# A change to a kernel

A Trainium2 kernel in Tile. Each change is traced through the code before it is run; then its result is given, and at the end why.

## The inputs

From the reference program:

~~~python
kernel_name = 'mk_seq_postln_d1_jaxref_r4_21fde0'
_drawn_inputs = setup_inputs
def setup_inputs(seed: int=0):
    np.random.seed(seed)
    _w = jnp.asarray
    def _L0_attn_setup():
        import jax, jax.numpy as jnp
        import numpy as np
        D_MODEL = 512
        NUM_HEADS = 16
        HEAD_DIM = D_MODEL // NUM_HEADS
        def _rotary(x, head_dim):
            T = x.shape[-2]
            pos = jnp.arange(T, dtype=jnp.float32)[:, None]
            dim = jnp.arange(head_dim // 2, dtype=jnp.float32)[None, :]
            angle = pos * (1.0 / jnp.power(10000.0, 2.0 * dim / head_dim))
            cos = jnp.cos(angle)
            sin = jnp.sin(angle)
            x1 = x[..., :head_dim // 2]
            x2 = x[..., head_dim // 2:]
            return jnp.concatenate([x1 * cos - x2 * sin, x2 * cos + x1 * sin], axis=-1)
        key = jax.random.key(seed)
        ks = jax.random.split(key, 9)
        B, T, D, H, HD = (2, 512, D_MODEL, NUM_HEADS, HEAD_DIM)
        s = 1.0 / np.sqrt(D)
        return {'x': jax.random.normal(ks[0], (B, T, D), jnp.float32), 'Wq': jax.random.normal(ks[1], (D, D), jnp.float32) * s, 'bq': jnp.zeros((D,), jnp.float32), 'Wk': jax.random.normal(ks[2], (D, HD), jnp.float32) * s, 'bk': jnp.zeros((HD,), jnp.float32), 'Wv': jax.random.normal(ks[3], (D, HD), jnp.float32) * s, 'bv': jnp.zeros((HD,), jnp.float32), 'Wo': jax.random.normal(ks[4], (D, D), jnp.float32) * s, 'bo': jnp.zeros((D,), jnp.float32)}
    _L0_attn_in = _L0_attn_setup()
    def _L0_ffn_setup():
        import jax, jax.numpy as jnp
        import numpy as np
        EPS = 1e-08
        def _quantize(w):
            gamma = jnp.mean(jnp.abs(w))
            return jnp.clip(jnp.round(w / (gamma + EPS)), -1.0, 1.0)
        def _bitlinear(x, w):
            return jnp.matmul(x, _quantize(w).T)
        key = jax.random.key(seed)
        k1, k2, k3, k4 = jax.random.split(key, 4)
        d, h = (512, 1408)
        x = jax.random.normal(k1, (4, 512, d), dtype=jnp.float32)
        w1 = jax.random.normal(k2, (h, d), dtype=jnp.float32)
        w2 = jax.random.normal(k3, (h, d), dtype=jnp.float32)
        w3 = jax.random.normal(k4, (d, h), dtype=jnp.float32)
        return {'x': x, 'w1': w1, 'w2': w2, 'w3': w3}
    _L0_ffn_in = _L0_ffn_setup()
    _d = {'L0_attn_x': _L0_attn_in['x'], 'L0_attn_Wq': _L0_attn_in['Wq'], 'L0_attn_bq': _L0_attn_in['bq'], 'L0_attn_Wk': _L0_attn_in['Wk'], 'L0_attn_bk': _L0_attn_in['bk'], 'L0_attn_Wv': _L0_attn_in['Wv'], 'L0_attn_bv': _L0_attn_in['bv'], 'L0_attn_Wo': _L0_attn_in['Wo'], 'L0_attn_bo': _L0_attn_in['bo'], 'L0_ffn_w1': _L0_ffn_in['w1'], 'L0_ffn_w2': _L0_ffn_in['w2'], 'L0_ffn_w3': _L0_ffn_in['w3']}
    _x0 = _d['L0_attn_x']
    _d['L0_attn_x'] = jax.random.normal(jax.random.fold_in(jax.random.key(seed), 1), (4, 512, 512), dtype=_x0.dtype)
    del _x0
    return _d
def setup_inputs(seed=0):
    import zlib
    import numpy as np
    out = dict(_drawn_inputs(seed))
    spreads = {'L0_attn_bq': (0.0, 0.553),
     'L0_attn_bk': (0.0, 0.764),
     'L0_attn_bv': (0.0, 0.1),
     'L0_attn_bo': (0.0, 0.1)}
    factors = {}
    for name, (base, spread) in spreads.items():
        noise = np.random.default_rng([zlib.crc32(name.encode()), seed]).standard_normal(out[name].shape)
        drawn = base * np.exp(spread * noise) if base else spread * noise
        out[name] = jnp.asarray(drawn.astype(out[name].dtype))
    for name, factor in factors.items():
        out[name] = (out[name] * factor).astype(out[name].dtype)
    return out
~~~

## The kernel

This version passes the check below.

~~~python
from contextlib import ExitStack
import concourse.bass as bass
import concourse.tile as tile
from concourse import mybir
from concourse.bass import ts
from concourse.masks import make_identity
from concourse._compat import with_exitstack
F32 = mybir.dt.float32
F32R = mybir.dt.float32r
BF16 = mybir.dt.bfloat16
I32 = mybir.dt.int32
AF = mybir.ActivationFunctionType
ALU = mybir.AluOpType
AX = mybir.AxisListType
PSUM = bass.MemoryType.PSUM
DRAM = bass.MemoryType.DRAM
P = 128
HD = 32
HALF = HD // 2
LN_EPS = 1e-5
Q_EPS = 1e-8
@with_exitstack
def postln_block(
    ctx: ExitStack,
    tc: tile.TileContext,
    x: bass.AP,
    xT: bass.AP,
    wq: bass.AP,
    bq: bass.AP,
    wkv: bass.AP,
    bkv: bass.AP,
    wo: bass.AP,
    bo: bass.AP,
    wf: bass.AP,
    cos: bass.AP,
    sin: bass.AP,
    out: bass.AP,
):
    nc = tc.nc
    B, T, D = x.shape
    NC = D // P
    NT = T // P
    NF = wf.shape[1]
    NG = P // HD
    SCALE = 1.0 / float(HD) ** 0.5
    W = 512
    WARM = 24
    const = ctx.enter_context(tc.tile_pool(name="const", bufs=1))
    small = ctx.enter_context(tc.tile_pool(name="small", bufs=2))
    work = ctx.enter_context(tc.tile_pool(name="work", bufs=2))
    xp = ctx.enter_context(tc.tile_pool(name="xp", bufs=8))
    hp = ctx.enter_context(tc.tile_pool(name="hp", bufs=8))
    wp = ctx.enter_context(tc.tile_pool(name="wp", bufs=4))
    esp = ctx.enter_context(tc.tile_pool(name="esp", bufs=6))
    dram = ctx.enter_context(tc.tile_pool(name="dram", bufs=1, space=DRAM))
    ps_sc = ctx.enter_context(tc.tile_pool(name="ps_sc", bufs=2, space=PSUM))
    ps_acc = ctx.enter_context(tc.tile_pool(name="ps_acc", bufs=1, space=PSUM))
    ps_mm = ctx.enter_context(tc.tile_pool(name="ps_mm", bufs=2, space=PSUM))
    pin = tc.keep_in_program_order
    def mm(out, lhsT, rhs, start, stop):
        tc.keep_in_program_order(nc.tensor.matmul(out, lhsT=lhsT, rhs=rhs, start=start, stop=stop))
    def move(out, in_):
        pin(nc.sync.dma_start(out=out, in_=in_))
    def transpose(out, in_, identity):
        tc.keep_in_program_order(nc.tensor.transpose(out, in_, identity))
    ident = const.tile([P, P], F32, name="ident")
    make_identity(nc, ident)
    ones = const.tile([P, P], F32, name="ones")
    nc.gpsimd.memset(ones, 1.0)
    ones_r = const.tile([P, P], F32R, name="ones_r")
    nc.gpsimd.memset(ones_r.bitcast(F32), 1.0)
    one_i = const.tile([P, NT], I32, name="one_i")
    nc.gpsimd.memset(one_i, 1)
    wkv_sb = const.tile([P, NC, P], F32, name="wkv_sb")
    wq_sb = const.tile([P, NC, NC, P], F32, name="wq_sb")
    wo_sb = const.tile([P, NC, D], F32, name="wo_sb")
    bq_sb = const.tile([P, NC], F32, name="bq_sb")
    bkv_sb = const.tile([P, 1], F32, name="bkv_sb")
    bo_sb = const.tile([P, D], F32, name="bo_sb")
    cos_sb = const.tile([P, T], F32, name="cos_sb")
    sin_sb = const.tile([P, T], F32, name="sin_sb")
    class Batch:
        def __init__(self):
            self.transposed = -1
            self.negm, self.mx, self.ctxT, self.qT, self.xT = {}, {}, {}, [], []
    batches = [Batch() for _ in range(B)]
    chunks = iter([(b, c) for b in range(B) for c in range(NC)])
    def load_xT(n):
        for _ in range(n):
            b, c = next(chunks, (None, None))
            if b is not None:
                batches[b].xT.append(work.tile([P, T], F32, tag="xT", name="xT", bufs=6))
                move(batches[b].xT[c], xT[b, :, c, :])
    move(wkv_sb, wkv)
    load_xT(NC)
    move(wq_sb[:, 0], wq[:, 0])
    move(bkv_sb, bkv)
    move(bq_sb, bq)
    move(cos_sb, cos)
    move(sin_sb, sin)
    for c in range(1, NC):
        move(wq_sb[:, c], wq[:, c])
    load_xT(2)
    warm = ps_mm.tile([P, P], F32, tag="mm", name="warm")
    for _ in range(WARM):
        mm(warm, ones, ones, True, True)
    kept = [[dram.tile([P, W], F32R, name=f"w{m}_{f}") for f in range(NF)] for m in range(3)]
    def quantized():
        order = ((0, False), (1, False), (0, True), (2, False), (1, True), (2, True))
        jobs = [(m, last, f) for m, last in order for f in range(NF)]
        raws, part, hi = {}, {}, {}
        def load(k):
            if k < len(jobs):
                m, _, f = jobs[k]
                raws[k] = wp.tile([P, W], F32, tag="wd", name="raw", bufs=5)
                nc.gpsimd.dma_start(out=raws[k], in_=wf[m, f])
        AHEAD = 3
        for k in range(AHEAD):
            load(k)
        for k, (m, last, f) in enumerate(jobs):
            load(k + AHEAD)
            raw = raws.pop(k)
            if not last:
                if f == 0:
                    part[m] = small.tile([P, NF], F32, tag="part", name="part", bufs=3)
                junk = work.tile([P, W], BF16, tag="th", name="junk")
                pin(nc.scalar.activation(junk, raw, AF.Abs, accum_out=part[m][:, f : f + 1]))
            else:
                if f == 0:
                    row = small.tile([P, 1], F32, tag="row", name="row")
                    nc.vector.tensor_reduce(row, part[m], AX.X, ALU.add)
                    pg = ps_mm.tile([P, 1], F32, tag="mm", name="pg")
                    mm(pg, ones, row, True, True)
                    gamma = small.tile([P, 1], F32, tag="gamma", name="gamma")
                    nc.vector.tensor_scalar(gamma, pg, 1.0 / (NF * W * P), Q_EPS, ALU.mult, ALU.add)
                    hi[m] = small.tile([P, 1], F32, tag="hi", name="hi")
                    nc.vector.tensor_scalar(hi[m], gamma, 0.5, None, ALU.mult)
                sgn = work.tile([P, W], BF16, tag="th", name="sgn")
                pin(nc.scalar.activation(sgn, raw, AF.Sign, bias=hi[m]))
                q = wp.tile([P, W], F32R, tag="wg", name="q")
                pin(nc.vector.scalar_tensor_tensor(q, raw, hi[m], sgn, ALU.is_gt, ALU.min))
                nc.gpsimd.dma_start(out=kept[m][f].bitcast(F32), in_=q.bitcast(F32))
            yield
    swap = [(i + HALF) % HD for i in range(HD)]
    def rotated(outs, src, bias, r, n, pool):
        w = work.tile([P, T], F32, tag="rot_b", name="w")
        a = work.tile([P, T], F32, tag="rot_c", name="a", bufs=1)
        if pool:
            nc.gpsimd.tensor_tensor(a[0:n], r[0:n], cos_sb[0:n], ALU.mult)
        else:
            nc.vector.scalar_tensor_tensor(a[0:n], src[0:n], bias[0:n], cos_sb[0:n], ALU.add, ALU.mult)
        nc.vector.stream_shuffle(w[0:n], r[0:n], swap)
        nc.vector.tensor_tensor(w[0:n], w[0:n], sin_sb[0:n], ALU.mult)
        for out, rows in outs:
            nc.vector.tensor_tensor(out, a[rows], w[rows], ALU.add)
    def project_in(b):
        s = batches[b]
        n = P - HD
        pk = ps_mm.tile([P, T], F32, tag="mm", name="pk")
        for c in range(NC):
            mm(pk, wkv_sb[:, c, :], s.xT[c], c == 0, c == NC - 1)
            if c == 1:
                yield -1.8
        kv = work.tile([P, T], F32, tag="rot_a", name="kv")
        nc.scalar.activation(kv, pk, AF.Identity, bias=bkv_sb)
        s.kT = work.tile([P, T], F32, tag="kT", name="kT", bufs=3)
        rotated(
            [(s.kT[0:n], slice(0, n)), (s.kT[n:P], slice(0, HD))], pk, bkv_sb, kv, n, b == 0
        )
        yield 1.8
        s.qT = []
        for c in range(NC):
            while 2 * NC + 2 <= b * NC + c and now - NT * (b * NC + c - 2 * NC - 2) < NT:
                yield 0
            pq = ps_mm.tile([P, T], F32, tag="mm", name="pq")
            for d in range(NC):
                mm(pq, wq_sb[:, c, d, :], s.xT[d], d == 0, d == NC - 1)
                if d == 1:
                    yield -1.8
            r = work.tile([P, T], F32, tag="rot_a", name="r")
            nc.scalar.activation(r, pq, AF.Identity, bias=bq_sb[:, c : c + 1])
            s.qT.append(work.tile([P, T], F32, tag="qT", name="qT", bufs=10))
            rotated(
                [(s.qT[c], slice(0, P))], pq, bq_sb[:, c : c + 1], r, P, b == 0
            )
            if c == 0:
                pv = ps_mm.tile([P, NT, HD], F32, tag="mm", name="pv")
                for t in range(NT):
                    transpose(pv[:, t, :], kv[n:P, ts(t, P)], ident[n:P, n:P])
                s.v = work.tile([P, NT, HD], F32, tag="v", name="v", bufs=3)
                nc.scalar.copy(s.v, pv)
            yield 1.8
        load_xT(NC)
    def maxima(b, c, t):
        s = batches[b]
        if t == 0:
            s.mx[c] = small.tile([P, NG, NT], F32, tag="mx", name="mx")
        for j in range(2):
            ps = ps_sc.tile([P, 2, T], F32, tag="sc", name="ps")
            for i in range(2):
                rows = ts(2 * j + i, HD)
                mm(ps[:, i, :], s.qT[c][rows, ts(t, P)], s.kT[rows, :], True, True)
            with tc.high_priority():
                nc.vector.tensor_reduce(s.mx[c][:, 2 * j : 2 * j + 2, t], ps, AX.X, ALU.max)
    def spread(b, c):
        s = batches[b]
        pm = ps_mm.tile([NG * NT, P], F32, tag="mm", name="pm")
        transpose(pm, s.mx[c].rearrange("p i t -> p (i t)"), ident)
        m = small.tile([NG * NT, 2, P], F32R, tag="m", name="m")
        mH, mL = m[:, 0, :], m[:, 1, :]
        nc.scalar.mul(mH, pm, -1.0)
        nc.vector.scalar_tensor_tensor(mL, pm, -1.0, mH.bitcast(F32), ALU.mult, ALU.subtract)
        s.negm[c] = work.tile([P, T], F32R, tag="negm", name="negm", bufs=3)
        yield
        rows = dram.tile([2, NG, T], F32, tag="rows", name="rows", bufs=3)
        move(rows.rearrange("n i (t k) -> (i t) n k", k=P), m.bitcast(F32))
        yield
        for n in range(2):
            move(s.negm[c].bitcast(F32).rearrange("(i r) k -> i r k", r=HD)[:, n], rows[n])
        yield
    def scores(b, c, t):
        s = batches[b]
        pss = []
        for j in range(2):
            ps = ps_sc.tile([P, 2, T], F32, tag="sc", name="ps")
            pss.append(ps)
            for i in range(2):
                rows = ts(2 * j + i, HD)
                mm(ps[:, i, :], s.kT[rows, ts(t, P)], s.qT[c][rows, :], True, False)
        for j, ps in enumerate(pss):
            for i in range(2):
                rows = slice(HD * (2 * j + i), HD * (2 * j + i) + 2)
                mm(ps[:, i, :], ones_r[rows, :], s.negm[c][rows, :], False, True)
        es = []
        for j, ps in enumerate(pss):
            e = esp.tile([P, 2, T], F32, tag="es", name="es")
            with tc.high_priority():
                nc.scalar.activation(e, ps, AF.Exp, scale=SCALE)
            es.append(e)
        if b > 0:
            if t == 0:
                s.first = es
            elif t == 1:
                s.total = [work.tile([P, 2, T], F32, tag=f"total{j}", name="total", bufs=1) for j in range(2)]
                for j in range(2):
                    nc.gpsimd.tensor_tensor(s.total[j], s.first[j], es[j], ALU.add)
            else:
                for j in range(2):
                    nc.gpsimd.tensor_tensor(s.total[j], s.total[j], es[j], ALU.add)
        return es
    def columns(out, left, right, start, stop):
        for i in range(NG):
            mm(out[ts(i, HD), :], left, right[i // 2][:, i % 2, :], start, stop)
    def weigh(b, c, t, es):
        s = batches[b]
        if t == 0:
            s.acc = ps_acc.tile([P, T], F32, tag="acc", name="acc")
            s.ctxT[c] = work.tile([P, T], F32, tag="ctxT", name="ctxT", bufs=6)
        columns(s.acc, s.v[:, t, :], es, t == 0, t == NT - 1)
        if b == 0:
            if t == 0:
                s.den = ps_acc.tile([P, T], F32, tag="den", name="den")
            columns(s.den, ones[:, 0:HD], es, t == 0, t == NT - 1)
        if t == NT - 1:
            nc.scalar.copy(s.ctxT[c], s.acc)
    def normalize(b, c):
        s = batches[b]
        if b > 0:
            s.den = ps_acc.tile([P, T], F32, tag="den", name="den")
            columns(s.den, ones[:, 0:HD], s.total, True, True)
        sums = work.tile([P, T], F32, tag="sums", name="sums", bufs=1)
        nc.scalar.copy(sums, s.den)
        yield
        flat = [dram.tile([NG, T], F32, tag=f"flat{i}", name="flat", bufs=3) for i in range(2)]
        move(flat[0], sums.rearrange("(i r) k -> i r k", r=HD)[:, 0])
        yield
        few = small.tile([P, NG * T // P], F32, tag="few", name="few")
        move(few, flat[0].rearrange("i (r j) -> (i r) j", r=HD))
        yield
        pin(nc.vector.reciprocal(few, few))
        move(flat[1].rearrange("i (r j) -> (i r) j", r=HD), few)
        yield
        rden = work.tile([P, T], F32, tag="rden", name="rden", bufs=1)
        for i in range(NG):
            move(rden[ts(i, HD), :], flat[1][i].partition_broadcast(HD))
        yield
        pin(nc.gpsimd.tensor_tensor(s.ctxT[c], s.ctxT[c], rden, ALU.mult))
        yield
    def layernorm(hs, mv):
        n = len(hs)
        v, y, a, shift = (
            small.tile([P, NT], F32, tag=f"ln{k}", name="ln")[:, 0:n] for k in range(4)
        )
        half = small.tile([P, NT], I32, tag="half", name="half")[:, 0:n]
        nc.vector.tensor_scalar(v, mv[:, :, 1], LN_EPS, None, ALU.add)
        nc.vector.tensor_tensor(half, v.bitcast(I32), one_i[:, 0:n], ALU.logical_shift_right)
        nc.vector.tensor_scalar(y.bitcast(I32), half, -1.0, float(0x5F3759DF), ALU.mult, ALU.add)
        for _ in range(3):
            nc.vector.tensor_tensor(a, y, y, ALU.mult)
            nc.vector.scalar_tensor_tensor(a, a, -0.5, v, ALU.mult, ALU.mult)
            nc.vector.scalar_tensor_tensor(y, a, 1.5, y, ALU.add, ALU.mult)
        nc.vector.scalar_tensor_tensor(shift, mv[:, :, 0], -1.0, y, ALU.mult, ALU.mult)
        for t, h in enumerate(hs):
            nc.scalar.activation(h, h, AF.Identity, bias=shift[:, t : t + 1], scale=y[:, t : t + 1])
    def stats(h, mv, t):
        st = small.tile([P, 6], F32, tag="st", name="st", bufs=4)
        nc.vector.bn_stats(st, h)
        nc.vector.bn_aggr(mv[:, t, :], st)
    def load_x(b):
        batches[b].x = []
        for t in range(NT):
            xt = xp.tile([P, D], F32, tag="x", name="xt")
            move(xt, x[b, ts(t, P), :])
            nc.gpsimd.tensor_tensor(xt, xt, bo_sb, ALU.add)
            batches[b].x.append(xt)
        yield
    def split(head, tail, whole):
        nc.scalar.copy(head, whole)
        nc.vector.tensor_tensor(tail, whole, head.bitcast(F32), ALU.subtract)
    def load_weight(m, f):
        tag, bufs = ("wd", 5) if m == 2 else ("wg", 4)
        w = wp.tile([P, W], F32R, tag=tag, name=tag, bufs=bufs)
        move(w.bitcast(F32), kept[m][f].bitcast(F32))
        return w
    def project_out(b):
        s = batches[b]
        s.transposed = 0
        mv = small.tile([P, NT, 2], F32, tag="mv", name="mv")
        for t in range(NT):
            po = ps_mm.tile([P, D], F32, tag="mm", name="po")
            for c in range(NC):
                mm(po, s.ctxT[c][:, ts(t, P)], wo_sb[:, c, :], c == 0, c == NC - 1)
                if c == 1:
                    yield -1.8
            nc.vector.tensor_tensor(s.x[t], s.x[t], po, ALU.add)
            stats(s.x[t], mv, t)
            if t == NT - 1:
                layernorm(s.x, mv)
                ready = slot + 3
            yield 1.8
        while slot < ready or (b and not batches[b - 1].y_done):
            yield 0
        s.y = [work.tile([P, NC, T], F32R, tag=f"y{i}", name=f"y{i}", bufs=1) for i in range(2)]
        s.y_done = False
        for t in range(NT):
            pt = ps_mm.tile([P, NC, P], F32, tag="mm", name="pt")
            for c in range(NC):
                transpose(pt[:, c, :], s.x[t][:, ts(c, P)], ident)
            split(s.y[0][:, :, ts(t, P)], s.y[1][:, :, ts(t, P)], pt)
            s.transposed = t + 1
            yield 0.9
        s.w = [load_weight(m, 0) for m in range(2)] + [load_weight(0, 1)]
        fill.add(feed_forward(b))
    def feed_forward(b):
        s = batches[b]
        mv = small.tile([P, NT, 2], F32, tag="mv2", name="mv2")
        after = [(m, f) for f in range(NF) for m in range(2)][3:]
        parts = [range(f, min(f + 4, NF)) for f in range(0, NF, 4)]
        w3 = [[] for _ in parts]
        th = {}
        def product(k, m):
            w = s.w.pop(0).rearrange("p (c m) -> p c m", c=NC)
            if after:
                s.w.append(load_weight(*after.pop(0)))
            if len(w3[k]) < len(parts[k]):
                w3[k].append(load_weight(2, parts[k][len(w3[k])]))
            g = ps_mm.tile([P, T], F32, tag="mm", name="gu")
            for c in range(NC):
                for i, part in enumerate(s.y):
                    mm(g, w[:, c, :], part[:, c, :], c == 0 and i == 0, c == NC - 1 and i == 1)
            return g
        def gate(k, f):
            th[f] = work.tile([P, T], F32, tag="th", name="th")
            nc.scalar.activation(th[f], product(k, 0), AF.Tanh, scale=0.5)
        for k, fs in enumerate(parts):
            h = []
            for f in fs:
                if f not in th:
                    gate(k, f)
                    yield 1.9
                up = product(k, 1)
                hw = work.tile([P, T], F32, tag="hw", name="hw")
                nc.vector.scalar_tensor_tensor(hw, th[f], 1.0, up, ALU.add, ALU.mult)
                h.append([hp.tile([P, T], F32R, tag="h", name=f"h{i}") for i in range(2)])
                split(*h[-1], hw)
                s.y_done = f == NF - 1
                yield 1.9
            if fs[-1] + 1 < NF:
                gate(k + 1, fs[-1] + 1)
                yield 1.9
            for t in range(NT):
                while fs[-1] + 1 == NF and b + 1 < B and 0 <= batches[b + 1].transposed <= t:
                    yield 0
                po = ps_mm.tile([P, D], F32, tag="mm", name="po")
                for n, w in enumerate(w3[k]):
                    for i in range(2):
                        mm(
                            po,
                            h[n][i][:, ts(t, P)],
                            w,
                            n == 0 and i == 0,
                            n == len(fs) - 1 and i == 1,
                        )
                nc.vector.scalar_tensor_tensor(s.x[t], po, 0.5, s.x[t], ALU.mult, ALU.add)
                if fs[-1] + 1 == NF:
                    stats(s.x[t], mv, t)
                    if b + 1 == B:
                        layernorm(s.x[t : t + 1], mv[:, t : t + 1, :])
                        late.append((slot + 1, store(b, t)))
                    elif t == NT - 1:
                        layernorm(s.x, mv)
                yield 0.24 * 2 * len(fs)
        if b + 1 < B:
            for t in range(NT):
                late.append((slot + 2, store(b, t)))
    def store(b, t):
        move(out[b, ts(t, P), :], batches[b].x[t])
        yield
    class Fill:
        def __init__(self):
            self.gens, self.urgent, self.due, self.turn, self.open = [], [], 0.0, True, None
        def add(self, gen):
            self.gens.append(gen)
        def next_of(self, gens):
            while gens:
                length = next(gens[0], None)
                if length is not None:
                    self.open = gens if length < 0 else None
                    return abs(length)
                gens.pop(0)
            return None
        def one(self):
            if self.open is not None:
                return self.next_of(self.open)
            kinds = (self.urgent, self.gens) if self.turn else (self.gens, self.urgent)
            for gens in kinds:
                length = self.next_of(gens)
                if length:
                    self.turn = gens is self.gens
                    return length
            return 0
        def draw(self, us):
            self.due += us
            least = us > 0
            while least or self.due > 0.9:
                least = False
                length = self.one()
                if not length:
                    self.due = 0.0
                    break
                self.due -= length
    fill = Fill()
    weights = quantized()
    def quantize(n):
        for _ in range(n):
            next(weights, None)
    steps = [(b, c, t) for b in range(B) for c in range(NC) for t in range(NT)]
    LEAD = 6
    PER = NC * NT
    late = []
    slot = 0
    now = -1
    def next_slot(us):
        nonlocal slot
        slot += 1
        fill.draw(us)
        for entry in list(late):
            if slot >= entry[0] and next(entry[1], "end") == "end":
                late.remove(entry)
    def find_maxima(n):
        if n >= len(steps):
            return
        b, c, t = steps[n]
        while len(batches[b].qT) <= c:
            fill.one()
        maxima(b, c, t)
        if t == NT - 1:
            late.append((slot + (1 if now < 0 else 2), spread(b, c)))
    def feed(b):
        fill.urgent.append(project_out(b))
        yield
    fill.add(project_in(0))
    while not batches[0].qT:
        fill.one()
    for b in range(1, B):
        fill.add(project_in(b))
    for n in range(LEAD):
        find_maxima(n)
        quantize(2)
        next_slot(3.0)
        if n == 0:
            move(wo_sb, wo.rearrange("(c p) m -> p c m", p=P))
            move(bo_sb, bo.partition_broadcast(P))
    last = None
    for n, (b, c, t) in enumerate(steps):
        now = n
        pace = (1.8, 4.0, 4.8, 4.6)[b]
        es = scores(b, c, t)
        if last is not None:
            weigh(*last)
        last = (b, c, t, es)
        if t == NT - 1:
            begin = slot + (4 if b else 3)
            late.append((begin, normalize(b, c)))
            if c == NC - 1:
                late.append((begin + 6, feed(b)))
                late.append((slot + 4, load_x(b)))
        next_slot(0.4 * pace if b else 0)
        find_maxima(n + LEAD)
        quantize(4)
        next_slot(0.6 * pace if b else pace)
    weigh(*last)
    while late:
        next_slot(3.0)
    while fill.gens or fill.urgent or late:
        next_slot(4.0)
def kernel(
    L0_attn_x, L0_attn_Wq, L0_attn_bq, L0_attn_Wk, L0_attn_bk, L0_attn_Wv, L0_attn_bv,
    L0_attn_Wo, L0_attn_bo, L0_ffn_w1, L0_ffn_w2, L0_ffn_w3,
):
    import numpy as np
    import concourse.bacc as bacc
    from concourse.bass_utils import run_bass_kernel_spmd
    f32 = np.float32
    B, T, D = L0_attn_x.shape
    F = L0_ffn_w1.shape[0]
    NC, NF = D // P, F // P
    pos = np.arange(T, dtype=f32)[:, None]
    dim = np.arange(HALF, dtype=f32)[None, :]
    angle = pos * (f32(1.0) / np.power(f32(10000.0), f32(2.0) * dim / f32(HD)))
    c, s = np.cos(angle).T, np.sin(angle).T
    cos = np.tile(np.concatenate([c, c]), (P // HD, 1))
    sin = np.tile(np.concatenate([-s, s]), (P // HD, 1))
    def tiles(w):
        return np.asarray(w).reshape(NF, P, NC, P).transpose(0, 3, 2, 1).reshape(NF, P, D)
    wk, wv = np.asarray(L0_attn_Wk), np.asarray(L0_attn_Wv)
    bk, bv = np.asarray(L0_attn_bk), np.asarray(L0_attn_bv)
    ins = {
        "x": L0_attn_x,
        "xT": np.asarray(L0_attn_x).reshape(B, T, NC, P).transpose(0, 3, 2, 1),
        "wq": np.asarray(L0_attn_Wq).reshape(NC, P, NC, P).transpose(1, 2, 0, 3),
        "bq": np.asarray(L0_attn_bq).reshape(-1, P).T,
        "wkv": np.concatenate([wk, wk, wk, wv], axis=1).reshape(NC, P, P).transpose(1, 0, 2),
        "bkv": np.concatenate([bk, bk, bk, bv])[:, None],
        "wo": L0_attn_Wo,
        "bo": L0_attn_bo,
        "wf": np.stack(
            [tiles(L0_ffn_w1), tiles(L0_ffn_w2), np.asarray(L0_ffn_w3).T.reshape(NF, P, D)]
        ),
        "cos": cos,
        "sin": sin,
    }
    nc = bacc.Bacc("TRN2", target_bir_lowering=False, num_devices=1)
    arrays, args = {}, []
    for name, a in ins.items():
        a = np.ascontiguousarray(a)
        arrays[f"in_{name}"] = a
        args.append(
            nc.dram_tensor(f"in_{name}", a.shape, mybir.dt.from_np(a.dtype), kind="ExternalInput").ap()
        )
    args.append(nc.dram_tensor("out_0", L0_attn_x.shape, F32, kind="ExternalOutput").ap())
    with tile.TileContext(nc) as tc:
        postln_block(tc, *args)
    r = run_bass_kernel_spmd(nc, [arrays], core_ids=[0])
    return r.results[0]["out_0"]
~~~

## The check

Each version is built for the chip and then run in the instruction-level simulator with its race detector on. The run must end, and the outputs must be finite and agree with the reference within bounds. A version can fail by a data race, a semaphore race, a deadlock, NaN or inf, wrong values, a read of memory that it has not written, or a refusal by the build. The simulator fills memory that was never written with NaN and refuses most reads of bytes that still belong to an earlier tile. Tile gives a tile its slot at its first write; tiles of one tag take their slots in the order in which the code first writes them, while other ready work may be reordered; a deadlock over slots is found when the kernel is built. The race detector takes semaphore waits and drains, with what follows from them, as order. Queue order serves between TensorE's matmuls and transposes, except in the row-tile case below; on another engine it does not order a compute instruction's write after an earlier compute instruction's read, whatever the distance. It also counts as data races, when nothing orders them, two engines on one PSUM bank and 32-partition quadrant, reads included; two matmuls from different row tiles of one tiling mode into one bank and quadrant; and two Pool instructions in which different Q7 cores both read or both write the same 16 partitions, the cores being counted from each operand's start partition. A wait on an engine's compute instruction covers its earlier compute instructions. Most reads of SBUF or PSUM bytes last written under another tensor's name are refused, padding included.

## Change 1, to the kernel above

~~~diff
--- before.py
+++ after.py
@@ -71,18 +71,20 @@
     nc.gpsimd.memset(ones_r.bitcast(F32), 1.0)
     one_i = const.tile([P, NT], I32, name="one_i")
     nc.gpsimd.memset(one_i, 1)
-    wkv_sb = const.tile([P, NC, P], F32, name="wkv_sb")
-    wq_sb = const.tile([P, NC, NC, P], F32, name="wq_sb")
+    wkv_sb = hp.tile([P, NC, P], F32, tag="h", name="wkv_sb")
+    wq_sb = [hp.tile([P, NC, P], F32, tag="h", name="wq_sb") for _ in range(NC)]
+    cos_sb = hp.tile([P, T], F32, tag="h", name="cos_sb")
+    sin_sb = hp.tile([P, T], F32, tag="h", name="sin_sb")
     wo_sb = const.tile([P, NC, D], F32, name="wo_sb")
     bq_sb = const.tile([P, NC], F32, name="bq_sb")
     bkv_sb = const.tile([P, 1], F32, name="bkv_sb")
     bo_sb = const.tile([P, D], F32, name="bo_sb")
-    cos_sb = const.tile([P, T], F32, name="cos_sb")
-    sin_sb = const.tile([P, T], F32, name="sin_sb")
     class Batch:
         def __init__(self):
             self.transposed = -1
-            self.negm, self.mx, self.ctxT, self.qT, self.xT = {}, {}, {}, [], []
+            self.negm, self.mx, self.ctxT, self.xT = {}, {}, {}, []
+            self.qd, self.q = {}, {}
+            self.done = 0
     batches = [Batch() for _ in range(B)]
     chunks = iter([(b, c) for b in range(B) for c in range(NC)])
     def load_xT(n):
@@ -93,13 +95,13 @@
                 move(batches[b].xT[c], xT[b, :, c, :])
     move(wkv_sb, wkv)
     load_xT(NC)
-    move(wq_sb[:, 0], wq[:, 0])
+    move(wq_sb[0], wq[:, 0])
     move(bkv_sb, bkv)
     move(bq_sb, bq)
     move(cos_sb, cos)
     move(sin_sb, sin)
     for c in range(1, NC):
-        move(wq_sb[:, c], wq[:, c])
+        move(wq_sb[c], wq[:, c])
     load_xT(2)
     warm = ps_mm.tile([P, P], F32, tag="mm", name="warm")
     for _ in range(WARM):
@@ -142,6 +144,9 @@
                 nc.gpsimd.dma_start(out=kept[m][f].bitcast(F32), in_=q.bitcast(F32))
             yield
     swap = [(i + HALF) % HD for i in range(HD)]
+    def halves(head, tail, whole):
+        nc.scalar.copy(head, whole)
+        nc.gpsimd.tensor_tensor(tail, whole, head.bitcast(F32), ALU.subtract)
     def rotated(outs, src, bias, r, n, pool):
         w = work.tile([P, T], F32, tag="rot_b", name="w")
         a = work.tile([P, T], F32, tag="rot_c", name="a", bufs=1)
@@ -156,52 +161,72 @@
     def project_in(b):
         s = batches[b]
         n = P - HD
+        while now < NC * NT * (b - 2):
+            yield 0
         pk = ps_mm.tile([P, T], F32, tag="mm", name="pk")
         for c in range(NC):
             mm(pk, wkv_sb[:, c, :], s.xT[c], c == 0, c == NC - 1)
-            if c == 1:
-                yield -1.8
         kv = work.tile([P, T], F32, tag="rot_a", name="kv")
         nc.scalar.activation(kv, pk, AF.Identity, bias=bkv_sb)
         s.kT = work.tile([P, T], F32, tag="kT", name="kT", bufs=3)
         rotated(
             [(s.kT[0:n], slice(0, n)), (s.kT[n:P], slice(0, HD))], pk, bkv_sb, kv, n, b == 0
         )
-        yield 1.8
-        s.qT = []
+        s.kr = work.tile([P, T], F32R, tag="kr", name="kr", bufs=3)
+        nc.scalar.copy(s.kr, s.kT)
+        low = slice(P // 2, P)
+        nc.gpsimd.tensor_tensor(s.kr[low], s.kT[low], s.kr[low].bitcast(F32), ALU.subtract)
+        yield 3.6
         for c in range(NC):
-            while 2 * NC + 2 <= b * NC + c and now - NT * (b * NC + c - 2 * NC - 2) < NT:
-                yield 0
             pq = ps_mm.tile([P, T], F32, tag="mm", name="pq")
             for d in range(NC):
-                mm(pq, wq_sb[:, c, d, :], s.xT[d], d == 0, d == NC - 1)
-                if d == 1:
-                    yield -1.8
+                mm(pq, wq_sb[c][:, d, :], s.xT[d], d == 0, d == NC - 1)
             r = work.tile([P, T], F32, tag="rot_a", name="r")
             nc.scalar.activation(r, pq, AF.Identity, bias=bq_sb[:, c : c + 1])
-            s.qT.append(work.tile([P, T], F32, tag="qT", name="qT", bufs=10))
-            rotated(
-                [(s.qT[c], slice(0, P))], pq, bq_sb[:, c : c + 1], r, P, b == 0
-            )
+            q = work.tile([P, T], F32, tag="q", name="q")
+            rotated([(q, slice(0, P))], pq, bq_sb[:, c : c + 1], r, P, b == 0)
+            q2 = work.tile([P, 2, T], F32R, tag="q2", name="q2")
+            halves(q2[:, 0, :], q2[:, 1, :], q)
+            s.done = c + 1
+            late.append((slot + 3, store_q(b, c, q, q2)))
             if c == 0:
                 pv = ps_mm.tile([P, NT, HD], F32, tag="mm", name="pv")
                 for t in range(NT):
                     transpose(pv[:, t, :], kv[n:P, ts(t, P)], ident[n:P, n:P])
                 s.v = work.tile([P, NT, HD], F32, tag="v", name="v", bufs=3)
                 nc.scalar.copy(s.v, pv)
-            yield 1.8
+            yield 3.6
         load_xT(NC)
-    def maxima(b, c, t):
-        s = batches[b]
-        if t == 0:
+    def store_q(b, c, q, q2):
+        whole = dram.tile([P, T], F32, tag="qw", name="qw", bufs=B * NC)
+        parts = dram.tile([NG, 2, HD, T], F32R, tag="qp", name="qp", bufs=B * NC)
+        move(whole, q)
+        for i in range(NG):
+            move(
+                parts[i].rearrange("n r t -> r n t").bitcast(F32), q2[ts(i, HD)].bitcast(F32)
+            )
+        batches[b].qd[c] = (whole, parts)
+        yield
+    def load_q(b, c):
+        q = batches[b].q[c] = work.tile([P, T], F32, tag="qT", name="qT", bufs=3)
+        move(q, batches[b].qd[c][0])
+    def load_head(b, c, i):
+        q = work.tile([P, T], F32R, tag="qr", name="qr", bufs=5)
+        for n in range(2):
+            move(
+                q[ts(n, P // 2)].bitcast(F32),
+                batches[b].qd[c][1][i].rearrange("n r t -> (n r) t").bitcast(F32),
+            )
+        return q
+    def maximum(b, c, i, t, q, own):
+        s = batches[b]
+        if i == 0 and t == 0:
             s.mx[c] = small.tile([P, NG, NT], F32, tag="mx", name="mx")
-        for j in range(2):
-            ps = ps_sc.tile([P, 2, T], F32, tag="sc", name="ps")
-            for i in range(2):
-                rows = ts(2 * j + i, HD)
-                mm(ps[:, i, :], s.qT[c][rows, ts(t, P)], s.kT[rows, :], True, True)
-            with tc.high_priority():
-                nc.vector.tensor_reduce(s.mx[c][:, 2 * j : 2 * j + 2, t], ps, AX.X, ALU.max)
+        pool, tag = (ps_acc, "den") if own else (ps_mm, "mm")
+        ps = pool.tile([P, T], F32, tag=tag, name="pmax")
+        mm(ps, q[:, ts(t, P)], s.kr, True, True)
+        with tc.high_priority():
+            nc.vector.tensor_reduce(s.mx[c][:, i, t : t + 1], ps, AX.X, ALU.max)
     def spread(b, c):
         s = batches[b]
         pm = ps_mm.tile([NG * NT, P], F32, tag="mm", name="pm")
@@ -226,7 +251,7 @@
             pss.append(ps)
             for i in range(2):
                 rows = ts(2 * j + i, HD)
-                mm(ps[:, i, :], s.kT[rows, ts(t, P)], s.qT[c][rows, :], True, False)
+                mm(ps[:, i, :], s.kT[rows, ts(t, P)], s.q[c][rows, :], True, False)
         for j, ps in enumerate(pss):
             for i in range(2):
                 rows = slice(HD * (2 * j + i), HD * (2 * j + i) + 2)
@@ -257,12 +282,13 @@
             s.acc = ps_acc.tile([P, T], F32, tag="acc", name="acc")
             s.ctxT[c] = work.tile([P, T], F32, tag="ctxT", name="ctxT", bufs=6)
         columns(s.acc, s.v[:, t, :], es, t == 0, t == NT - 1)
-        if b == 0:
-            if t == 0:
-                s.den = ps_acc.tile([P, T], F32, tag="den", name="den")
-            columns(s.den, ones[:, 0:HD], es, t == 0, t == NT - 1)
         if t == NT - 1:
             nc.scalar.copy(s.ctxT[c], s.acc)
+    def count(b, c, t, es):
+        s = batches[b]
+        if t == 0:
+            s.den = ps_acc.tile([P, T], F32, tag="den", name="den")
+        columns(s.den, ones[:, 0:HD], es, t == 0, t == NT - 1)
     def normalize(b, c):
         s = batches[b]
         if b > 0:
@@ -330,14 +356,12 @@
             po = ps_mm.tile([P, D], F32, tag="mm", name="po")
             for c in range(NC):
                 mm(po, s.ctxT[c][:, ts(t, P)], wo_sb[:, c, :], c == 0, c == NC - 1)
-                if c == 1:
-                    yield -1.8
             nc.vector.tensor_tensor(s.x[t], s.x[t], po, ALU.add)
             stats(s.x[t], mv, t)
             if t == NT - 1:
                 layernorm(s.x, mv)
                 ready = slot + 3
-            yield 1.8
+            yield 3.6
         while slot < ready or (b and not batches[b - 1].y_done):
             yield 0
         s.y = [work.tile([P, NC, T], F32R, tag=f"y{i}", name=f"y{i}", bufs=1) for i in range(2)]
@@ -418,20 +442,17 @@
         yield
     class Fill:
         def __init__(self):
-            self.gens, self.urgent, self.due, self.turn, self.open = [], [], 0.0, True, None
+            self.gens, self.urgent, self.due, self.turn = [], [], 0.0, True
         def add(self, gen):
             self.gens.append(gen)
         def next_of(self, gens):
             while gens:
                 length = next(gens[0], None)
                 if length is not None:
-                    self.open = gens if length < 0 else None
-                    return abs(length)
+                    return length
                 gens.pop(0)
             return None
         def one(self):
-            if self.open is not None:
-                return self.next_of(self.open)
             kinds = (self.urgent, self.gens) if self.turn else (self.gens, self.urgent)
             for gens in kinds:
                 length = self.next_of(gens)
@@ -441,9 +462,7 @@
             return 0
         def draw(self, us):
             self.due += us
-            least = us > 0
-            while least or self.due > 0.9:
-                least = False
+            while self.due > 0.9:
                 length = self.one()
                 if not length:
                     self.due = 0.0
@@ -456,48 +475,71 @@
             next(weights, None)
     steps = [(b, c, t) for b in range(B) for c in range(NC) for t in range(NT)]
     LEAD = 6
-    PER = NC * NT
     late = []
     slot = 0
     now = -1
-    def next_slot(us):
+    heads = {}
+    HEADS = 3
+    def due():
         nonlocal slot
         slot += 1
-        fill.draw(us)
         for entry in list(late):
             if slot >= entry[0] and next(entry[1], "end") == "end":
                 late.remove(entry)
-    def find_maxima(n):
-        if n >= len(steps):
+    def ask(k):
+        for n in range(len(heads), min(k + 1, len(steps))):
+            b, c, i = steps[n]
+            if c not in batches[b].qd:
+                break
+            heads[n] = load_head(b, c, i)
+    def find_maxima(k, t, own=False):
+        if k >= len(steps):
             return
-        b, c, t = steps[n]
-        while len(batches[b].qT) <= c:
-            fill.one()
-        maxima(b, c, t)
-        if t == NT - 1:
+        b, c, i = steps[k]
+        if t == 0:
+            ask(k + HEADS)
+            while k not in heads:
+                if batches[b].done <= c:
+                    fill.one()
+                due()
+                ask(k)
+        maximum(b, c, i, t, heads[k], own)
+        if i == NG - 1 and t == NT - 1:
             late.append((slot + (1 if now < 0 else 2), spread(b, c)))
     def feed(b):
         fill.urgent.append(project_out(b))
         yield
     fill.add(project_in(0))
-    while not batches[0].qT:
-        fill.one()
     for b in range(1, B):
         fill.add(project_in(b))
+    for _ in range(3):
+        fill.one()
+        due()
     for n in range(LEAD):
-        find_maxima(n)
-        quantize(2)
-        next_slot(3.0)
+        for t in range(NT):
+            find_maxima(n, t)
+            if t % 2:
+                fill.draw(2.0)
+                due()
         if n == 0:
             move(wo_sb, wo.rearrange("(c p) m -> p c m", p=P))
             move(bo_sb, bo.partition_broadcast(P))
+        if n == 2:
+            load_q(0, 0)
+        quantize(1)
     last = None
     for n, (b, c, t) in enumerate(steps):
         now = n
-        pace = (1.8, 4.0, 4.8, 4.6)[b]
+        part = (1.15, 4.0, 4.8, 4.6)[b] / 3
+        if t == 1 and n + NT <= len(steps) - 1:
+            load_q(*steps[n + NT - 1][:2])
+        find_maxima(n + LEAD, 0, b > 0)
         es = scores(b, c, t)
         if last is not None:
             weigh(*last)
+        find_maxima(n + LEAD, 1)
+        if last is not None and last[0] == 0:
+            count(*last)
         last = (b, c, t, es)
         if t == NT - 1:
             begin = slot + (4 if b else 3)
@@ -505,15 +547,18 @@
             if c == NC - 1:
                 late.append((begin + 6, feed(b)))
                 late.append((slot + 4, load_x(b)))
-        next_slot(0.4 * pace if b else 0)
-        find_maxima(n + LEAD)
-        quantize(4)
-        next_slot(0.6 * pace if b else pace)
+        fill.draw(part)
+        due()
+        find_maxima(n + LEAD, 2, b > 0)
+        quantize(3)
+        fill.draw(part)
+        find_maxima(n + LEAD, 3)
+        fill.draw(part)
+        due()
     weigh(*last)
-    while late:
-        next_slot(3.0)
     while fill.gens or fill.urgent or late:
-        next_slot(4.0)
+        fill.draw(3.0)
+        due()
 def kernel(
     L0_attn_x, L0_attn_Wq, L0_attn_bq, L0_attn_Wk, L0_attn_bk, L0_attn_Wv, L0_attn_bv,
     L0_attn_Wo, L0_attn_bo, L0_ffn_w1, L0_ffn_w2, L0_ffn_w3,
~~~

### Trace

1. The diff, in order.
   - `wkv_sb`, four `wq_sb`, `cos_sb` and `sin_sb` move from `const` to pool `hp`, tag "h" (8 slots).
   - `Batch` gets `qd`, `q`, `done`; loads index `wq_sb[c]`.
   - `halves` is new, with a Pool subtract.
   - `project_in` gets a gate on `now`, `kr` (F32R, 3 slots), tags "q" and "q2", and a late `store_q`. Negative yields go.
   - `store_q`, `load_q`, `load_head` are new, on DRAM tags "qw", "qp" and SBUF tags "qT" (3) and "qr" (5).
   - `maximum` replaces `maxima`: one bank per tile, from `ps_mm` or, with `own`, from `ps_acc` tag "den".
   - `scores` reads `s.q[c]`.
   - The `den` matmuls move from `weigh` into `count`.
   - `project_out` and `Fill` lose the open-group mechanism.
   - `due`, `ask`, `find_maxima` and the main loop are rewritten.

2. Tag "h". Seven tiles of 512 F32 per partition fill 7 of 8 slots. Could a `feed_forward` tile need one of these while a later `project_in` still has to read it? `next_of` runs only `gens[0]`; `project_in(1..3)` are added before the loop, and `fill.add(feed_forward(b))` appends behind them. All reads of the seven tiles are therefore written before the first `h0`, `h1`. Closed.

3. Gate `while now < NC * NT * (b - 2)`. For b=0 and 1 the bound is -32 and -16, so `now = -1` passes. b=2 opens at now=0, b=3 at now=16. Maxima for batch 2 start at k=32, that is n=26; those for batch 3 at k=48, n=42. The loop `while k not in heads` can then advance both. No endless Python loop.

4. The `kr` mathematics. `kT` holds k four times: rows 0:96 from the projection, 96:128 copied from `slice(0, HD)`. `kr` rows 0:64 are the high part, twice; rows 64:128 become `kT - kr`, the low part, twice. `load_head` writes `(n r)` = high, low into rows 0:64 and again into 64:128. The K=128 product is qH·kH + qL·kH + qH·kL + qL·kL. It is right for head i, and every row is written before the read.

5. Heads. `ask(k + 3)` keeps at most 4 heads live against 5 slots. `store_q` writes `qw` and `qp` before `qd[c]` is set, and `ask` breaks while it is missing. The DRAM tags have `bufs=B * NC`, that is 16, one for each `store_q`. `load_q(0, 0)` comes after n=2 of the lead loop; `load_q(*steps[n + 3][:2])` at t=1 names the next group, whose maxima already ran. `qT` needs 2 of its 3 slots.

6. Space. `const` loses 14 KiB and "qT" 14 KiB. New are `kr` 6, "q" 4, "q2" 8 and "qr" 10 KiB, 28 in all. No net growth. PSUM: `ps_sc` 2 × 2 banks, `ps_acc` acc and den, `ps_mm` 2, total 8. A `pmax` tile is one bank of 512 F32.

7. The Pool subtract on `s.kr[low]` starts at partition 64 with 64 partitions. By the check's counting, its core 0 works on 64:80, while the next Pool multiply, `a[0:n]` from `r` and `cos_sb` with n=128, gives 64:80 to core 4. The Trainium skill's GPSIMD page says consecutive Pool instructions are no barrier between cores. Does the multiply wait on the subtract? It needs `r` from ScalarE and the release of `a` by VectorE's adds; neither is downstream of the subtract. No printed wait closes this. The preceding multiply is ordered, through the VectorE add and the ScalarE copy. This stays a possible race, met only if the kernel builds.

8. Tag "den", one slot. Who holds it in batch 0? `count(*last)` runs one step behind `scores`. For group c=3: n=13 writes t=0 and takes the slot, n=14 t=1, n=15 t=2, and n=16 t=3, because then `last = (0, 3, 3)` and `last[0] == 0`. The reader is `nc.scalar.copy(sums, s.den)` in `normalize`. That entry is added at n=15 with `begin = slot + 3`; two `due()` calls per step leave slot+2 at the end of n=15, so it fires at the first `due()` of n=16.

9. Who else wants that slot? At n=16 b is 1, and the step reads in order:
   - `find_maxima(n + LEAD, 0, b > 0)`: k=22, below 64, `own` True; `maximum` calls `ps_acc.tile(..., tag="den")` and issues `mm(ps, q[:, ts(t, P)], s.kr, True, True)`;
   - `es = scores(...)`, `weigh(*last)`;
   - `find_maxima(n + LEAD, 1)` in `ps_mm`;
   - `count(*last)` for (0, 3, 3), the last four matmuls into the old `den`;
   - `due()`, with the copy to `sums`.

10. Can the `pmax` matmul get its slot? The old `den` is released only after all its accessors: the t=3 columns and the ScalarE copy. Both are written later in step 16. Could TensorE run those columns first? `mm` wraps every matmul in `tc.keep_in_program_order`, so the columns of `count(0, 3, 3)` stay behind the `pmax` matmul. The `pmax` matmul waits on the release, the release waits on the columns, and the columns wait on `pmax`. That is a cycle of slots.

11. Is there an escape? A second slot: `ps_acc` has bufs=1. `own` False at n=16: `b > 0` is true there. A skip: `count` is conditioned only on the batch of `last`, which is 0. The old code had `weigh` write the last `den` columns and kept all maxima in `ps_sc`, so tag "den" had no such competitor.

12. Other uses of "den". At n below 16, `own` is False. Between groups in batch 0, `den` of (0, 0) gets its last columns at n=4 and its copy at the first `due()` of n=4; the next `den` starts in n=5, in order. For b>0, `normalize` writes `den` and copies it together, so each `pmax` before it ends with its own reduce. Only the change of batch at n=16 is crossed.

13. Weighing. The slot cycle at n=16 follows from fixed Python order and pinned matmuls, holds on every schedule, and is met at build. The partition-64 Pool subtract is a possible race that needs a built kernel. The forecast is a deadlock over the `den` slot found by the build.

Verdict before the run: it deadlocks (chance of passing: 4 in 100).

### Result

The version deadlocked.

~~~text
DeadlockException: Deadlock detected!
Tile pmax_1685 (needed by I-1686, InstMatmult from kernel.py::61) is waiting for a slot of tag 'den' of pool 'ps_acc' (bufs=1); all of that tag's slots are held by den_1489.
Tile raw_1741 (needed by I-1742, InstDMACopy from kernel.py::118) is waiting for a slot of tag 'wd' of pool 'wp' (bufs=5); all of that tag's slots are held by raw_1651, raw_1658, raw_1665, raw_1719, raw_1726.
If the tiles on a line above must be live at the same time, raise bufs= for their tag or give some of them another tag.
  line 607, in kernel: with tile.TileContext(nc) as tc:
~~~

## Trying a fix

Steps 8 to 11 found it: `pmax_1685`, needed by I-1686, waits for the single `den` slot held by `den_1489`, whose last columns are pinned behind it. The `raw_1741` line is likely downstream. A repair keeps `own` false at n=16, t=0. Step 7's partition-64 Pool subtract is mended too.

~~~diff
--- before.py
+++ after.py
@@ -176,5 +176,5 @@
         nc.scalar.copy(s.kr, s.kT)
         low = slice(P // 2, P)
-        nc.gpsimd.tensor_tensor(s.kr[low], s.kT[low], s.kr[low].bitcast(F32), ALU.subtract)
+        nc.vector.tensor_tensor(s.kr[low], s.kT[low], s.kr[low].bitcast(F32), ALU.subtract)
         yield 3.6
         for c in range(NC):
@@ -534,5 +534,5 @@
         if t == 1 and n + NT <= len(steps) - 1:
             load_q(*steps[n + NT - 1][:2])
-        find_maxima(n + LEAD, 0, b > 0)
+        find_maxima(n + LEAD, 0, n > NC * NT)
         es = scores(b, c, t)
         if last is not None:
~~~

At n=16 the first maximum uses `ps_mm`; the last `count` and the copy to `sums` are then written before the t=2 maximum takes `den`. No slot or byte is added. VectorE reads both inputs from partition 64, and the remaining Pool operations start at partition 0. The main risk is the two-slot `q` and `q2` tags: each store comes three `due()` calls later, and batch 3 only just leaves room. Numerical bounds are also untested. Chance of passing: 77 in 100.

The patched version passed the check.

The run confirms that the `den` deadlock is gone and that the rest passes the check; the patched version was not run on a chip. The second hunk, on the `find_maxima` line, cures the fault and gives up only the `den` bank for the t=0 maximum at n=16. Calling that one maximum after the first `due()` of n=16 is another place to mend, which no run tested. The VectorE hunk gives up Pool's share of `kr`; no run tested it alone, so its need is not proven.

## Why change 1 failed

The rule that decides the case is that a tile whose tag has one slot gets it only after every accessor of the previous tile, while a matmul pinned ahead of such an accessor cannot be passed by it. The first half is how Tile releases a slot, and the message shows it; the second is the code's `mm`, which pins every matmul. Before the change no maximum used `ps_acc`: `maxima` took its tiles from `ps_sc`, and `den` was left to the sums alone.

On a chip. The build stops while the instructions are being ordered, so no program exists and nothing reaches a chip.

The trace in hindsight. Steps 8 to 11 decided it.

Step 5 is false where it says of `load_q` at t=1 "whose maxima already ran". At n=1 it loads group (0, 1), heads k=4 to 7. Only 4, 5 and 6 have run; k=7 runs later in that step. The load stays sound, because `qd` was already set for that group.

The possible race of step 7 is not decided by these runs: the first build stopped before it could be met, and the patched version has that subtract on VectorE. The lines behind the space, head and `hp` steps are unchanged in the patched version, which passed.

To carry over. When a new tile borrows a single-slot tag from a running accumulation, write out the change-over step in program order and check that the old tile's last matmul and its copy are written before the new tile's first write. Pinned matmuls cannot be reordered to free the slot.
